# Moving the group-norm statistics from VectorE to ScalarE, and rebalancing depthwise taps, accumulation and output folding across TensorE, VectorE and GpSimd

A Trainium2 kernel in raw Bass, reviewed for correctness before it was run.

## The reference

~~~python
import numpy as np
import jax
import jax.numpy as jnp
def _softmax(x, axis=-1):
    return jax.nn.softmax(x, axis=axis)
def _gelu(x):
    return jax.nn.gelu(x, approximate=True)
def _silu(x):
    return jax.nn.silu(x)
def _sigmoid(x):
    return jax.nn.sigmoid(x)
def _layernorm(x, axis=-1, eps=1e-5):
    m = jnp.mean(x, axis=axis, keepdims=True)
    v = jnp.var(x, axis=axis, keepdims=True)
    return (x - m) / jnp.sqrt(v + eps)
def _scatter_add(tgt, idx, src, axis=0):
    return tgt.at[idx].add(src)
def _segment_sum(src, seg, n):
    return jax.ops.segment_sum(src, seg, n)
kernel_name = 'mk_conv_preact_d1_conv_nchw256_efd0a5'
def setup_inputs(seed: int = 0):
    np.random.seed(seed)
    _w = jnp.asarray
    def _rec_inputs():
        import jax
        import jax.numpy as jnp
        _gk = jax.random.key(seed)
        x = -0.0003957 + 1 * jax.random.normal(jax.random.fold_in(_gk, 1), (16, 256, 56, 56), jnp.float32)
        return x
    x = _rec_inputs()
    def _L0_conv_setup():
        import jax, jax.numpy as jnp
        import numpy as np
        OFFSETS8 = ((0, 1), (0, -1), (1, 0), (-1, 0), (1, 1), (1, -1), (-1, 1), (-1, -1))
        DIRS = 8
        key = jax.random.key(seed)
        k1, k2, k3, k4 = jax.random.split(key, 4)
        B, C, H, W = (16, 256, 56, 56)
        x = jax.random.normal(k1, (B, C, H, W), dtype=jnp.float32)
        dw_weight = jax.random.normal(k2, (C, 1, 3, 3), dtype=jnp.float32) * 0.1
        pw_weight = jax.random.normal(k3, (DIRS * C, C), dtype=jnp.float32) * 0.05
        pw_bias = jax.random.normal(k4, (DIRS * C,), dtype=jnp.float32) * 0.01
        return {'x': x, 'dw_weight': dw_weight, 'pw_weight': pw_weight, 'pw_bias': pw_bias}
    _L0_conv_all = _L0_conv_setup()
    _L0_conv_in = {k: v for k, v in _L0_conv_all.items() if k in ('dw_weight', 'pw_weight', 'pw_bias', )}
    del _L0_conv_all
    return {
        "x": x,
        "L0_conv_dw_weight": _L0_conv_in["dw_weight"],
        "L0_conv_pw_weight": _L0_conv_in["pw_weight"],
        "L0_conv_pw_bias": _L0_conv_in["pw_bias"],
    }
def reference(x, L0_conv_dw_weight, L0_conv_pw_weight, L0_conv_pw_bias):
    import jax
    import jax.numpy as jnp
    def _L0_conv_ref(x, dw_weight, pw_weight, pw_bias):
        import jax, jax.numpy as jnp
        import numpy as np
        OFFSETS8 = ((0, 1), (0, -1), (1, 0), (-1, 0), (1, 1), (1, -1), (-1, 1), (-1, -1))
        DIRS = 8
        B, C, H, W = x.shape
        h = jax.lax.conv_general_dilated(x, dw_weight, window_strides=(1, 1), padding=((1, 1), (1, 1)), dimension_numbers=('NCHW', 'OIHW', 'NCHW'), feature_group_count=C)
        h = jax.nn.gelu(h, approximate=False)
        maps = jnp.einsum('bchw,oc->bohw', h, pw_weight) + pw_bias[None, :, None, None]
        maps = maps.reshape(B, DIRS, C, H, W)
        out = jnp.zeros_like(x)
        for i, (dx, dy) in enumerate(OFFSETS8):
            diff = jnp.roll(x, shift=(dy, dx), axis=(-2, -1)) - x
            out = out + maps[:, i] * diff
        return out
    def _gn(v, G=32, eps=1e-5):
        B_, C_, H_, W_ = v.shape
        g = v.reshape(B_, G, C_ // G, H_, W_)
        m = jnp.mean(g, axis=(2, 3, 4), keepdims=True)
        s = jnp.var(g, axis=(2, 3, 4), keepdims=True)
        return ((g - m) / jnp.sqrt(s + eps)).reshape(v.shape)
    def _ln_c(v, eps=1e-6):
        m = jnp.mean(v, axis=1, keepdims=True)
        s = jnp.var(v, axis=1, keepdims=True)
        return (v - m) / jnp.sqrt(s + eps)
    def _ln_t(v, eps=1e-5):
        m = jnp.mean(v, axis=-1, keepdims=True)
        s = jnp.var(v, axis=-1, keepdims=True)
        return (v - m) / jnp.sqrt(s + eps)
    def _to_tokens(v):
        B_, C_, H_, W_ = v.shape
        return v.reshape(B_, C_, H_ * W_).transpose(0, 2, 1)
    def _from_tokens(t, like):
        B_, C_, H_, W_ = like.shape
        return t.transpose(0, 2, 1).reshape(B_, C_, H_, W_)
    x = x + _L0_conv_ref(_gn(x), L0_conv_dw_weight, L0_conv_pw_weight, L0_conv_pw_bias)
    return x
_drawn_inputs = setup_inputs
def setup_inputs(seed=0):
    import zlib
    import numpy as np
    out = dict(_drawn_inputs(seed))
    spreads = {}
    factors = {}
    for name, (base, spread) in spreads.items():
        noise = np.random.default_rng([zlib.crc32(name.encode()), seed]).standard_normal(out[name].shape)
        drawn = base * np.exp(spread * noise) if base else spread * noise
        out[name] = jnp.asarray(drawn.astype(out[name].dtype))
    for name, factor in factors.items():
        out[name] = (out[name] * factor).astype(out[name].dtype)
    return out
~~~

## The kernel before

This version passed the check below.

~~~python
import concourse.bass as bass
from concourse import mybir
from contextlib import ExitStack
def preact_directional_conv(nc, x, pw_t, pw_b, dw, out):
    F32, F32R = mybir.dt.float32, mybir.dt.float32r
    ALU, ACT, AX = mybir.AluOpType, mybir.ActivationFunctionType, mybir.AxisListType
    P = 128
    B, C, H, W = x.shape
    HALVES = C // P
    DIRS = 8
    ROWS = 8
    TILES = H // ROWS
    PX = ROWS * W
    HP, WP = H + 2, W + 2
    TR = ROWS + 2
    PLANE = HP * WP
    GROUP = 8
    EPS = 1e-5
    STEPS = 2 * TILES
    BODIES = B // 2
    BANK = 512
    E3 = (ROWS + 1) * WP
    E1 = ROWS * WP
    PAIRS = ((0, 1, 1, WP), (2, 3, 3, 1), (4, 7, 0, WP + 1), (6, 5, 2, WP - 1))
    NP = len(PAIRS)
    TAPS_PE = ((0, 1, 2, 3), (0, 1, 2, 3))
    TAPS_DVE = tuple(tuple(t for t in range(9) if t not in pe) for pe in TAPS_PE)
    ND = max(len(t) for t in TAPS_PE)
    def taps_before(n, g):
        return n * (len(TAPS_DVE[0]) + len(TAPS_DVE[1])) + sum(len(t) for t in TAPS_DVE[:g])
    PAIRS_BODY = STEPS * HALVES * NP
    GROUPS = [q % 3 for q in range(PAIRS_BODY - 1)] + [1]
    def last_user(q):
        p = q - 1
        while GROUPS[p % PAIRS_BODY] != GROUPS[q]:
            p -= 1
        return p
    x_src = x.rearrange("b (g p) h w -> b g p h w", p=P)
    out_dst = out.rearrange("b (g p) h w -> b p g (h w)", p=P)
    ctx = ExitStack()
    with ctx:
        def sb(name, shape, dt=F32):
            return ctx.enter_context(nc.sbuf_tensor(name, shape, dt))
        def sem(name):
            return ctx.enter_context(nc.semaphore(name))
        def window(base, dims):
            return bass.AP(base.tensor, base.offset, [list(base.ap[0])] + [list(d) for d in dims])
        GUARD = 2
        xpad_t = [sb(f"xpad{i}", [P, GUARD + HALVES * PLANE]) for i in range(2)]
        xpad = [t[:, GUARD:].rearrange("p (g r c) -> p g r c", g=HALVES, c=WP) for t in xpad_t]
        xn = [sb(f"xn{i}", [P, HALVES, TR, WP]) for i in range(2)]
        xhi = [sb(f"xhi{i}", [P, HALVES, TR, WP], F32R) for i in range(2)]
        xlo = [sb(f"xlo{i}", [P, HALVES, TR, WP], F32R) for i in range(2)]
        hid = [sb(f"hid{i}", [P, HALVES, PX]) for i in range(2)]
        hhi = [sb(f"hhi{i}", [P, HALVES, PX], F32R) for i in range(2)]
        hlo = [sb(f"hlo{i}", [P, HALVES, PX], F32R) for i in range(2)]
        ediff = [sb(f"ediff{i}", [P, 3 * E3 + E1]) for i in range(2)]
        acc = [sb(f"acc{i}", [P, 2, PX]) for i in range(2)]
        outb = [sb(f"outb{i}", [P, HALVES, PX]) for i in range(2)]
        w_raw = xpad_t[1][:, 0:HALVES * DIRS * C].rearrange("p (k m) -> p k m", k=HALVES)
        w_hi = sb("w_hi", [P, HALVES, DIRS * C], F32R)
        w_lo = sb("w_lo", [P, HALVES, DIRS * C], F32R)
        dw_f = sb("dw_f", [P, HALVES, 9])
        dw_hi = sb("dw_hi", [P, HALVES, 9], F32R)
        dw_lo = sb("dw_lo", [P, HALVES, 9])
        diag_hi = sb("diag_hi", [P, HALVES, ND, P], F32R)
        diag_lo = sb("diag_lo", [P, HALVES, ND, P], F32R)
        ident = sb("ident", [P, P])
        pb_f = sb("pb_f", [P, HALVES, DIRS])
        zeros = sb("zeros", [P, HALVES, 1, WP])
        neg_half = sb("neg_half", [P, HALVES])
        bn = sb("bn", [P, HALVES, TILES, 6])
        moments = sb("moments", [P, 32])
        mom_t = sb("mom_t", [P, 32])
        sums = sb("sums", [P, 4])
        mean_t = sb("mean_t", [P, 32])
        dev_t = sb("dev_t", [P, 32])
        devs_t = sb("devs_t", [P, 32])
        mean_b = sb("mean_b", [P, 32])
        devs_b = sb("devs_b", [P, 32])
        var_eps = sb("var_eps", [P, HALVES])
        neg_mean = sb("neg_mean", [P, HALVES])
        rstd = [sb(f"rstd{i}", [P, HALVES]) for i in range(2)]
        shift = [sb(f"shift{i}", [P, HALVES]) for i in range(2)]
        bias = [sb(f"bias{i}", [P, HALVES, DIRS]) for i in range(2)]
        psum = ctx.enter_context(nc.psum_tensor("psum", [P, 8, BANK], F32))
        def conv_bank(g):
            return psum[:, g, 0:PX]
        def maps(q):
            b = 2 + 2 * GROUPS[q % PAIRS_BODY]
            return psum[:, b:b + 2, 0:PX]
        weights_in = sem("weights_in")
        small_in = sem("small_in")
        x_in = [sem(f"x_in{i}") for i in range(2)]
        out_sent = [sem(f"out_sent{i}") for i in range(2)]
        consts = sem("consts")
        split = sem("split")
        taps_split = sem("taps_split")
        stat = sem("stat")
        scales = sem("scales")
        wraps = sem("wraps")
        xn_s = sem("xn_s")
        xhi_s = sem("xhi_s")
        xlo_s = sem("xlo_s")
        conv_s = sem("conv_s")
        tap_s = sem("tap_s")
        gelu_s = sem("gelu_s")
        hhi_s = sem("hhi_s")
        hlo_s = sem("hlo_s")
        ediff_s = sem("ediff_s")
        maps_s = sem("maps_s")
        biased_s = sem("biased_s")
        prod_s = sem("prod_s")
        acc_s = sem("acc_s")
        fold_s = sem("fold_s")
        final_s = sem("final_s")
        PROD0, ACC0, FINAL0, SENT0 = NP, NP - 1, HALVES, 16
        STAT = HALVES * TILES + 14
        CONSTS = 7
        block = ctx.enter_context(nc.Block())
        def loop(engine, body):
            with engine.Fori(0, BODIES - 1) as i:
                body(i * STEPS, i * 2, False)
            body((BODIES - 1) * STEPS, (BODIES - 1) * 2, True)
        @block.sync
        def _(sp):
            def load_image(b, par):
                for g in range(HALVES):
                    sp.dma_start(xpad[par][:, g, 1:H + 1, 1:W + 1], x_src[b, g]).then_inc(x_in[par], 16)
            load_image(0, 0)
            for par in range(2):
                sp.sem_inc(out_sent[par], SENT0)
            sp.dma_start(dw_f[:], dw.rearrange("(g p) t -> p g t", p=P)).then_inc(small_in, 16)
            sp.dma_start(pb_f[:], pw_b).then_inc(small_in, 16)
            sp.dma_start(w_raw, pw_t.rearrange("(k p) m -> p k m", p=P)).then_inc(weights_in, 16)
            sp.wait_ge(split, 2)
            def body(n0, b0, last):
                for nl in range(STEPS):
                    t, par = nl % TILES, (nl // TILES) % 2
                    if t == 0 and not (last and nl):
                        sp.wait_ge(final_s, n0 * 2 + nl * 2 + FINAL0)
                        load_image(b0 + par + 1, 1 - par)
                    sp.wait_ge(final_s, n0 * 2 + (nl * 2 + 2 + FINAL0))
                    sp.dma_start(out_dst[b0 + par, :, :, t * PX:(t + 1) * PX],
                                 outb[nl % 2][:]).then_inc(out_sent[nl % 2], 16)
            loop(sp, body)
            for par in range(2):
                sp.wait_ge(out_sent[par], 16 * B * TILES // 2 + SENT0)
        @block.gpsimd
        def _(pool):
            nc.gpsimd.memset(ident[:], 0.0).then_inc(consts, 1)
            pool.wait_ge(consts, 1)
            nc.gpsimd.affine_select(out=ident[:], in_=ident[:], compare_op=ALU.not_equal, fill=1.0, base=0,
                                    pattern=[[-1, P]], channel_multiplier=1).then_inc(consts, 1)
            nc.gpsimd.memset(neg_half[:], -0.5).then_inc(consts, 1)
            nc.gpsimd.memset(zeros[:], 0.0).then_inc(consts, 1)
            nc.gpsimd.memset(xpad_t[0][:, 0:GUARD], 0.0).then_inc(consts, 1)
            for par in range(2):
                nc.gpsimd.memset(xn[par][:], 0.0).then_inc(consts, 1)
            pool.sem_inc(final_s, FINAL0)
            def norm_scales(j, par):
                pool.wait_ge(stat, j * STAT + STAT)
                nc.gpsimd.tensor_tensor(rstd[par][:], var_eps[:], neg_half[:], ALU.pow).then_inc(scales, 1)
                pool.wait_ge(scales, j * 3 + 1)
                nc.gpsimd.tensor_tensor(shift[par][:], neg_mean[:], rstd[par][:], ALU.mult).then_inc(scales, 1)
                nc.gpsimd.tensor_tensor(bias[par][:], pb_f[:], window(rstd[par][:], [[1, HALVES], [0, DIRS]]),
                                        ALU.mult).then_inc(scales, 1)
            def split_x(n, nl):
                par = nl % 2
                pool.wait_ge(xhi_s, n + 1)
                nc.gpsimd.tensor_tensor(xlo[par][:], xn[par][:], xhi[par][:].bitcast(F32),
                                        ALU.subtract).then_inc(xlo_s, 1)
            def split_h(n, nl):
                par = nl % 2
                pool.wait_ge(hhi_s, n + 1)
                nc.gpsimd.tensor_tensor(hlo[par][:], hid[par][:], hhi[par][:].bitcast(F32),
                                        ALU.subtract).then_inc(hlo_s, 1)
            def differences(n, nl, b, g):
                t, par = nl % TILES, (nl // TILES) % 2
                top = GUARD + g * PLANE + t * ROWS * WP
                above = xpad_t[par][:, top - 1:top]
                center = xpad_t[par][:, top + WP:top + WP + 1]
                left = xpad_t[par][:, top + WP - 1:top + WP]
                if t == 0 and g == 0:
                    pool.wait_ge(wraps, b * 4 + 4)
                pool.wait_ge(prod_s, n * 2 * NP + (g * NP - NP + PROD0))
                nc.gpsimd.tensor_tensor(
                    window(ediff[g][:, 0:1], [[E3, 3], [1, E3]]), window(above, [[1, 3], [1, E3]]),
                    window(center, [[0, 3], [1, E3]]), ALU.subtract).then_inc(ediff_s, 1)
                nc.gpsimd.tensor_tensor(
                    ediff[g][:, 3 * E3:], window(left, [[1, E1]]), window(center, [[1, E1]]),
                    ALU.subtract).then_inc(ediff_s, 1)
            def finish(n, nl, g):
                t, par = nl % TILES, (nl // TILES) % 2
                if g == 0:
                    pool.wait_ge(out_sent[nl % 2], (n - nl) * 8 + (16 * (nl // 2) + SENT0))
                pool.wait_ge(acc_s, n * 2 * (NP - 1) + (g + 1) * (NP - 1) + ACC0)
                o = outb[nl % 2][:, g, :]
                nc.gpsimd.tensor_tensor(o, acc[g][:, 0, :], acc[g][:, 1, :], ALU.subtract).then_inc(fold_s, 1)
                pool.wait_ge(fold_s, n * 2 + g + 1)
                o = o.rearrange("p (r c) -> p r c", c=W)
                nc.gpsimd.tensor_tensor(o, o, xpad[par][:, g, t * ROWS + 1:(t + 1) * ROWS + 1, 1:W + 1],
                                        ALU.add).then_inc(final_s, 1)
            pool.wait_ge(consts, CONSTS)
            pool.wait_ge(small_in, 32)
            norm_scales(0, 0)
            split_x(0, 0)
            split_x(1, 1)
            differences(0, 0, 0, 0)
            pool.wait_ge(split, 2)
            nc.gpsimd.memset(xpad_t[1][:, 0:GUARD], 0.0).then_inc(consts, 1)
            pool.wait_ge(consts, CONSTS + 1)
            split_h(0, 0)
            split_x(2, 2)
            def body(n0, b0, last):
                for nl in range(STEPS):
                    t, par, n = nl % TILES, nl // TILES, n0 + nl
                    for g in range(HALVES):
                        if g == 0:
                            differences(n, nl, b0 + par, 1)
                            if not (last and nl + 1 >= STEPS):
                                split_h(n + 1, nl + 1)
                        else:
                            if not (last and nl + 1 >= STEPS):
                                differences(n + 1, nl + 1, b0 + (nl + 1) // TILES, 0)
                            if not (last and nl + 3 >= STEPS):
                                split_x(n + 3, nl + 3)
                            if t == 3 and not (last and par):
                                norm_scales(b0 + par + 1, 1 - par)
                        finish(n, nl, g)
            loop(pool, body)
        @block.scalar
        def _(act):
            def wrap(b, par):
                act.wait_ge(x_in[par], (b - par) * 16 + 32)
                v = xpad[par]
                nc.scalar.copy(v[:, :, 1:H + 1, 0:1], v[:, :, 1:H + 1, W:W + 1]).then_inc(wraps, 1)
                nc.scalar.copy(v[:, :, 1:H + 1, W + 1:WP], v[:, :, 1:H + 1, 1:2]).then_inc(wraps, 1)
                act.wait_ge(wraps, b * 4 + 2)
                nc.scalar.copy(v[:, :, 0:1, :], v[:, :, H:H + 1, :]).then_inc(wraps, 1)
                nc.scalar.copy(v[:, :, H + 1:HP, :], v[:, :, 1:2, :]).then_inc(wraps, 1)
            def normalise(nl, b):
                t, par, ip = nl % TILES, nl % 2, (nl // TILES) % 2
                r0, r1 = (1 if t == 0 else 0), (TR - 1 if t == TILES - 1 else TR)
                if t == 0:
                    nc.scalar.copy(xn[par][:, :, 0:1, :], zeros[:]).then_inc(xn_s, 1)
                    act.wait_ge(scales, b * 3 + 3)
                if t == TILES - 1:
                    nc.scalar.copy(xn[par][:, :, TR - 1:TR, :], zeros[:]).then_inc(xn_s, 1)
                for g in range(HALVES):
                    nc.scalar.activation(
                        xn[par][:, g, r0:r1, 1:W + 1], xpad[ip][:, g, t * ROWS + r0:t * ROWS + r1, 1:W + 1],
                        ACT.Identity, bias=shift[ip][:, g:g + 1], scale=rstd[ip][:, g:g + 1]).then_inc(xn_s, 1)
            def split_x_hi(nl, b):
                t, par = nl % TILES, nl % 2
                act.wait_ge(xn_s, b * (2 * TILES + 2) + (2 * (t + 1) + 1 + (t == TILES - 1)))
                nc.scalar.copy(xhi[par][:], xn[par][:]).then_inc(xhi_s, 1)
            def gelu(n, nl, g):
                act.wait_ge(tap_s, taps_before(n, g + 1))
                nc.scalar.activation(hid[nl % 2][:, g, :], conv_bank(g), ACT.Gelu).then_inc(gelu_s, 1)
            def split_h_hi(n, nl):
                act.wait_ge(gelu_s, n * 2 + 2)
                nc.scalar.copy(hhi[nl % 2][:], hid[nl % 2][:]).then_inc(hhi_s, 1)
            def add_bias(n0, q, k):
                ip, g = (q // (2 * NP * TILES)) % 2, (q // NP) % 2
                for side in range(2):
                    d = PAIRS[k][side]
                    act.wait_ge(maps_s, n0 * (4 * NP) + (2 * q + side + 1))
                    m = maps(q)[:, side, :]
                    nc.scalar.activation(m, m, ACT.Identity, bias=bias[ip][:, g, d:d + 1],
                                         scale=rstd[ip][:, g:g + 1]).then_inc(biased_s, 1)
            wrap(0, 0)
            act.wait_ge(consts, CONSTS)
            normalise(0, 0)
            split_x_hi(0, 0)
            normalise(1, 0)
            split_x_hi(1, 0)
            gelu(0, 0, 0)
            gelu(0, 0, 1)
            split_h_hi(0, 0)
            normalise(2, 0)
            split_x_hi(2, 0)
            gelu(1, 1, 0)
            def body(n0, b0, last):
                for nl in range(STEPS):
                    t, par, n = nl % TILES, nl // TILES, n0 + nl
                    more = lambda k: not (last and nl + k >= STEPS)
                    b3 = b0 + (nl + 3) // TILES
                    q = nl * 2 * NP
                    add_bias(n0, q, 0)
                    if more(1):
                        gelu(n + 1, nl + 1, 1)
                    add_bias(n0, q + 1, 1)
                    if more(1):
                        split_h_hi(n + 1, nl + 1)
                    add_bias(n0, q + 2, 2)
                    if more(3):
                        normalise(nl + 3, b3)
                    add_bias(n0, q + 3, 3)
                    if more(3):
                        split_x_hi(nl + 3, b3)
                    add_bias(n0, q + 4, 0)
                    if more(2):
                        gelu(n + 2, nl + 2, 0)
                    add_bias(n0, q + 5, 1)
                    if t == 2 and not (last and par):
                        wrap(b0 + par + 1, 1 - par)
                    add_bias(n0, q + 6, 2)
                    add_bias(n0, q + 7, 3)
            loop(act, body)
        @block.vector
        def _(dve):
            def image_stats(b, par, first, count):
                for c in range(first, first + count):
                    g, t = divmod(c, TILES)
                    if c == 0:
                        dve.wait_ge(x_in[par], (b - par) * 16 + 32)
                    nc.vector.bn_stats(bn[:, g, t, :], xpad[par][:, g, 1 + t * ROWS:1 + (t + 1) * ROWS, 1:W + 1]
                                       ).then_inc(stat, 1)
            def group_stats(b):
                done = [HALVES * TILES]
                def then(ins):
                    ins.then_inc(stat, 1)
                    done[0] += 1
                def wait():
                    dve.wait_ge(stat, b * STAT + done[0])
                by8 = lambda v: v.rearrange("p (a e) -> p a e", e=GROUP)
                wide = lambda v: window(v, [[1, 32 // GROUP], [0, GROUP]])
                wait()
                then(nc.vector.memset(moments[:, 2 * HALVES:], 0.0))
                for g in range(HALVES):
                    then(nc.vector.bn_aggr(moments[:, 2 * g:2 * g + 2], bn[:, g, :, :].rearrange("p t s -> p (t s)")))
                wait()
                then(nc.vector.transpose(mom_t[:], moments[:]))
                wait()
                then(nc.vector.reduce_sum(sums[:], by8(mom_t[:]), axis=AX.X))
                wait()
                then(nc.vector.tensor_scalar(by8(mean_t[:]), wide(sums[:]), 1.0 / GROUP, None, ALU.mult))
                wait()
                then(nc.vector.tensor_tensor(dev_t[:], mom_t[:], mean_t[:], ALU.subtract))
                wait()
                then(nc.vector.tensor_tensor(dev_t[:], dev_t[:], dev_t[:], ALU.mult))
                wait()
                then(nc.vector.reduce_sum(sums[:], by8(dev_t[:]), axis=AX.X))
                wait()
                then(nc.vector.tensor_scalar(by8(devs_t[:]), wide(sums[:]), 1.0 / GROUP, None, ALU.mult))
                wait()
                then(nc.vector.transpose(mean_b[:], mean_t[:]))
                then(nc.vector.transpose(devs_b[:], devs_t[:]))
                wait()
                then(nc.vector.scalar_tensor_tensor(var_eps[:], mean_b[:, 1:4:2], EPS, devs_b[:, 0:3:2],
                                                    ALU.add, ALU.add))
                then(nc.vector.tensor_scalar(neg_mean[:], mean_b[:, 0:3:2], -1.0, None, ALU.mult))
            def multiply(n0, q, k):
                m, g = q // NP, (q // NP) % 2
                if k == 0:
                    dve.wait_ge(ediff_s, n0 * 4 + (2 * m + 2))
                    dve.wait_ge(final_s, n0 * 2 + (m - 1 + FINAL0))
                dve.wait_ge(biased_s, n0 * (4 * NP) + (2 * q + 2))
                _, _, e, step = PAIRS[k]
                diff = window(ediff[g][:, e * E3 + 1:e * E3 + 2], [[step, 2], [WP, ROWS], [1, W]])
                a = maps(q).rearrange("p s (r c) -> p s r c", c=W)
                to = acc[g][:].rearrange("p s (r c) -> p s r c", c=W) if k == 0 else a
                nc.vector.tensor_tensor(to, a, diff, ALU.mult).then_inc(prod_s, 1)
            def accumulate(n0, q, k):
                m, g = q // NP, (q // NP) % 2
                dve.wait_ge(prod_s, n0 * (2 * NP) + (q + 1 + PROD0))
                if k > 1:
                    dve.wait_ge(acc_s, n0 * 2 * (NP - 1) + (m * (NP - 1) + k - 1 + ACC0))
                nc.vector.tensor_tensor(acc[g][:], maps(q), acc[g][:], ALU.add).then_inc(acc_s, 1)
            def tap(n, nl, g, j):
                if j >= len(TAPS_DVE[g]):
                    return
                ky, kx = divmod(TAPS_DVE[g][j], 3)
                if j == 0:
                    dve.wait_ge(conv_s, n * 2 + (g + 1))
                else:
                    dve.wait_ge(tap_s, taps_before(n, g) + j)
                bank = conv_bank(g).rearrange("p (r c) -> p r c", c=W)
                nc.vector.scalar_tensor_tensor(
                    bank, xn[nl % 2][:, g, ky:ky + ROWS, kx:kx + W], dw_f[:, g, TAPS_DVE[g][j]:TAPS_DVE[g][j] + 1],
                    bank, ALU.mult, ALU.add).then_inc(tap_s, 1)
            image_stats(0, 0, 0, HALVES * TILES)
            group_stats(0)
            dve.wait_ge(small_in, 32)
            nc.vector.tensor_copy(dw_hi[:], dw_f[:]).then_inc(taps_split, 1)
            dve.wait_ge(taps_split, 1)
            nc.vector.tensor_tensor(dw_lo[:], dw_f[:], dw_hi[:].bitcast(F32), ALU.subtract).then_inc(taps_split, 1)
            dve.wait_ge(taps_split, 2)
            dve.wait_ge(consts, 2)
            for g in range(HALVES):
                for j, t in enumerate(TAPS_PE[g]):
                    for diag, w in ((diag_hi, dw_hi[:].bitcast(F32)), (diag_lo, dw_lo[:])):
                        nc.vector.tensor_scalar(diag[:, g, j, :], ident[:], w[:, g, t:t + 1], None,
                                                ALU.mult).then_inc(taps_split, 1)
            dve.wait_ge(weights_in, 16)
            nc.vector.tensor_copy(w_hi[:], w_raw).then_inc(split, 1)
            dve.wait_ge(split, 1)
            nc.vector.tensor_tensor(w_lo[:], w_raw, w_hi[:].bitcast(F32), ALU.subtract).then_inc(split, 1)
            dve.sem_inc(prod_s, PROD0)
            dve.sem_inc(acc_s, ACC0)
            for n in range(2):
                for g in range(HALVES):
                    for j in range(9):
                        tap(n, n, g, j)
            MEASURE = {(1, 1): 3, (2, 0): 4, (2, 1): 4, (3, 0): 3}
            def body(n0, b0, last):
                for nl in range(STEPS):
                    t, par, n = nl % TILES, nl // TILES, n0 + nl
                    first = 0
                    for g in range(HALVES):
                        q = (nl * 2 + g) * NP
                        taps = not (last and nl + 2 >= STEPS)
                        def beside(j):
                            if taps:
                                tap(n + 2, nl + 2, g, j)
                        measure = MEASURE.get((t, g), 0) if not (last and par) else 0
                        done = sum(v for k, v in MEASURE.items() if k < (t, g))
                        multiply(n0, q, 0)
                        if measure:
                            image_stats(b0 + par + 1, 1 - par, done, measure)
                        multiply(n0, q + 1, 1)
                        beside(0)
                        accumulate(n0, q + 1, 1)
                        beside(1)
                        multiply(n0, q + 2, 2)
                        beside(2)
                        accumulate(n0, q + 2, 2)
                        beside(3)
                        multiply(n0, q + 3, 3)
                        beside(4)
                        accumulate(n0, q + 3, 3)
                        for j in range(5, 9):
                            beside(j)
                        if (t, g) == (3, 0) and not (last and par):
                            group_stats(b0 + par + 1)
            loop(dve, body)
        @block.tensor
        def _(pe):
            def conv(n, nl, g):
                par, bank = nl % 2, conv_bank(g)
                pe.wait_ge(xhi_s, n + 1)
                if not (isinstance(n, int) and n == 0):
                    pe.wait_ge(gelu_s, n * 2 + (g - 1))
                def products(diag, xs, start, stop):
                    for j, t in enumerate(TAPS_PE[g]):
                        ky, kx = divmod(t, 3)
                        last = nc.tensor.matmul(bank, diag[:, g, j, :], xs[par][:, g, ky:ky + ROWS, kx:kx + W],
                                                start=start and j == 0, stop=stop and j == len(TAPS_PE[g]) - 1)
                    return last
                products(diag_hi, xhi, True, False)
                products(diag_lo, xhi, False, False)
                pe.wait_ge(xlo_s, n + 1)
                products(diag_hi, xlo, False, True).then_inc(conv_s, 1)
            def pointwise(n0, n, nl, q, k):
                par, g = nl % 2, (q // NP) % 2
                p = last_user(q)
                if p % NP == 0:
                    pe.wait_ge(prod_s, n0 * (2 * NP) + (p + 1 + PROD0))
                else:
                    pe.wait_ge(acc_s, n0 * 2 * (NP - 1) + ((p // NP) * (NP - 1) + p % NP + ACC0))
                if g == 0 and k == 0:
                    pe.wait_ge(hhi_s, n + 1)
                for side in range(2):
                    col = PAIRS[k][side] * C + g * P
                    steps = [(w, hhi, kk) for kk in range(HALVES) for w in (w_hi, w_lo)]
                    steps += [(w_hi, hlo, kk) for kk in range(HALVES)]
                    for s, (w, h, kk) in enumerate(steps):
                        if g == 0 and k == 0 and side == 0 and s == 2 * HALVES:
                            pe.wait_ge(hlo_s, n + 1)
                        last = nc.tensor.matmul(maps(q)[:, side, :], w[:, kk, col:col + P], h[par][:, kk, :],
                                                start=s == 0, stop=s == len(steps) - 1)
                    last.then_inc(maps_s, 1)
            pe.wait_ge(taps_split, 2 + 2 * sum(len(t) for t in TAPS_PE))
            for n in range(2):
                for g in range(HALVES):
                    conv(n, n, g)
            pe.wait_ge(split, 2)
            def body(n0, b0, last):
                for nl in range(STEPS):
                    n = n0 + nl
                    for g in range(HALVES):
                        q = (nl * 2 + g) * NP
                        pointwise(n0, n, nl, q, 0)
                        if not (last and nl + 2 >= STEPS):
                            conv(n + 2, nl + 2, g)
                        for k in range(1, NP):
                            pointwise(n0, n, nl, q + k, k)
            loop(pe, body)
def kernel(x, L0_conv_dw_weight, L0_conv_pw_weight, L0_conv_pw_bias):
    import numpy as np
    import concourse.bacc as bacc
    from concourse.bass_utils import run_bass_kernel_spmd
    x = np.ascontiguousarray(x)
    arrays = {
        "x": x,
        "pw_t": np.ascontiguousarray(np.asarray(L0_conv_pw_weight).T),
        "pw_b": np.ascontiguousarray(np.asarray(L0_conv_pw_bias).reshape(8, -1, 128).transpose(2, 1, 0)),
        "dw": np.ascontiguousarray(L0_conv_dw_weight).reshape(x.shape[1], 9),
    }
    nc = bacc.Bacc("TRN2", target_bir_lowering=False, num_devices=1)
    args = {k: nc.dram_tensor(k, a.shape, mybir.dt.from_np(a.dtype), kind="ExternalInput").ap()
            for k, a in arrays.items()}
    out = nc.dram_tensor("out", x.shape, mybir.dt.float32, kind="ExternalOutput").ap()
    preact_directional_conv(nc, out=out, **args)
    r = run_bass_kernel_spmd(nc, [arrays], core_ids=[0])
    return r.results[0]["out"]
~~~

## The change

The change redistributes work in the pre-activation directional convolution. Image statistics leave VectorE's `bn_stats`: ScalarE now takes a mean pass and a centred-square pass, using `accum_out` on 14-row slices. One depthwise tap per half moves from TensorE to VectorE. For half 1, the last direction pair's product goes to a `spare` buffer that GpSimd adds in. GpSimd then finishes both halves of a tile at once, one step behind, with `acc` double-buffered by step parity.

~~~diff
--- before.py
+++ after.py
@@ -18,17 +18,22 @@
     EPS = 1e-5
     STEPS = 2 * TILES
     BODIES = B // 2
     BANK = 512
+    SLICES = 4
+    SROWS = H // SLICES
     E3 = (ROWS + 1) * WP
     E1 = ROWS * WP
     PAIRS = ((0, 1, 1, WP), (2, 3, 3, 1), (4, 7, 0, WP + 1), (6, 5, 2, WP - 1))
     NP = len(PAIRS)
-    TAPS_PE = ((0, 1, 2, 3), (0, 1, 2, 3))
+    TAPS_PE = ((0, 1, 2), (0, 1, 2))
     TAPS_DVE = tuple(tuple(t for t in range(9) if t not in pe) for pe in TAPS_PE)
     ND = max(len(t) for t in TAPS_PE)
     def taps_before(n, g):
         return n * (len(TAPS_DVE[0]) + len(TAPS_DVE[1])) + sum(len(t) for t in TAPS_DVE[:g])
+    SPARED = (0, 1)
+    ADDS = tuple(NP - 1 - sp for sp in SPARED)
+    ACCS = sum(ADDS)
     PAIRS_BODY = STEPS * HALVES * NP
     GROUPS = [q % 3 for q in range(PAIRS_BODY - 1)] + [1]
     def last_user(q):
         p = q - 1
@@ -54,9 +59,10 @@
         hid = [sb(f"hid{i}", [P, HALVES, PX]) for i in range(2)]
         hhi = [sb(f"hhi{i}", [P, HALVES, PX], F32R) for i in range(2)]
         hlo = [sb(f"hlo{i}", [P, HALVES, PX], F32R) for i in range(2)]
         ediff = [sb(f"ediff{i}", [P, 3 * E3 + E1]) for i in range(2)]
-        acc = [sb(f"acc{i}", [P, 2, PX]) for i in range(2)]
+        acc = [sb(f"acc{i}", [P, HALVES, 2, PX]) for i in range(2)]
+        spare = sb("spare", [P, 2, PX])
         outb = [sb(f"outb{i}", [P, HALVES, PX]) for i in range(2)]
         w_raw = xpad_t[1][:, 0:HALVES * DIRS * C].rearrange("p (k m) -> p k m", k=HALVES)
         w_hi = sb("w_hi", [P, HALVES, DIRS * C], F32R)
         w_lo = sb("w_lo", [P, HALVES, DIRS * C], F32R)
@@ -68,9 +74,13 @@
         ident = sb("ident", [P, P])
         pb_f = sb("pb_f", [P, HALVES, DIRS])
         zeros = sb("zeros", [P, HALVES, 1, WP])
         neg_half = sb("neg_half", [P, HALVES])
-        bn = sb("bn", [P, HALVES, TILES, 6])
+        squares_out = sb("squares_out", [P, SROWS, W])
+        part_sums = sb("part_sums", [P, HALVES, SLICES])
+        part_neg = sb("part_neg", [P, HALVES, SLICES])
+        part_sq = sb("part_sq", [P, HALVES, SLICES])
+        neg_mean_c = sb("neg_mean_c", [P, HALVES])
         moments = sb("moments", [P, 32])
         mom_t = sb("mom_t", [P, 32])
         sums = sb("sums", [P, 4])
         mean_t = sb("mean_t", [P, 32])
@@ -90,13 +100,14 @@
             b = 2 + 2 * GROUPS[q % PAIRS_BODY]
             return psum[:, b:b + 2, 0:PX]
         weights_in = sem("weights_in")
         small_in = sem("small_in")
-        x_in = [sem(f"x_in{i}") for i in range(2)]
+        x_in = [[sem(f"x_in{i}{g}") for g in range(HALVES)] for i in range(2)]
         out_sent = [sem(f"out_sent{i}") for i in range(2)]
         consts = sem("consts")
         split = sem("split")
         taps_split = sem("taps_split")
+        measure = sem("measure")
         stat = sem("stat")
         scales = sem("scales")
         wraps = sem("wraps")
         xn_s = sem("xn_s")
@@ -111,13 +122,18 @@
         maps_s = sem("maps_s")
         biased_s = sem("biased_s")
         prod_s = sem("prod_s")
         acc_s = sem("acc_s")
+        spare_s = sem("spare_s")
         fold_s = sem("fold_s")
         final_s = sem("final_s")
-        PROD0, ACC0, FINAL0, SENT0 = NP, NP - 1, HALVES, 16
-        STAT = HALVES * TILES + 14
-        CONSTS = 7
+        PROD0, ACC0, SPARE0, FOLD0, FINAL0, SENT0 = 2 * NP, ACCS, 1, 2, 1, 16
+        MEASURES = 2 * HALVES * SLICES + HALVES
+        STAT = 14
+        CONSTS = 8
+        assert sum(SPARED) <= 1
+        def added(n0, nl, g):
+            return n0 * ACCS + (nl * ACCS + sum(ADDS[:g]) + ACC0)
         block = ctx.enter_context(nc.Block())
         def loop(engine, body):
             with engine.Fori(0, BODIES - 1) as i:
                 body(i * STEPS, i * 2, False)
@@ -125,9 +141,9 @@
         @block.sync
         def _(sp):
             def load_image(b, par):
                 for g in range(HALVES):
-                    sp.dma_start(xpad[par][:, g, 1:H + 1, 1:W + 1], x_src[b, g]).then_inc(x_in[par], 16)
+                    sp.dma_start(xpad[par][:, g, 1:H + 1, 1:W + 1], x_src[b, g]).then_inc(x_in[par][g], 16)
             load_image(0, 0)
             for par in range(2):
                 sp.sem_inc(out_sent[par], SENT0)
             sp.dma_start(dw_f[:], dw.rearrange("(g p) t -> p g t", p=P)).then_inc(small_in, 16)
@@ -137,11 +153,11 @@
             def body(n0, b0, last):
                 for nl in range(STEPS):
                     t, par = nl % TILES, (nl // TILES) % 2
                     if t == 0 and not (last and nl):
-                        sp.wait_ge(final_s, n0 * 2 + nl * 2 + FINAL0)
+                        sp.wait_ge(final_s, n0 + (nl + FINAL0))
                         load_image(b0 + par + 1, 1 - par)
-                    sp.wait_ge(final_s, n0 * 2 + (nl * 2 + 2 + FINAL0))
+                    sp.wait_ge(final_s, n0 + (nl + 1 + FINAL0))
                     sp.dma_start(out_dst[b0 + par, :, :, t * PX:(t + 1) * PX],
                                  outb[nl % 2][:]).then_inc(out_sent[nl % 2], 16)
             loop(sp, body)
             for par in range(2):
@@ -153,12 +169,15 @@
             nc.gpsimd.affine_select(out=ident[:], in_=ident[:], compare_op=ALU.not_equal, fill=1.0, base=0,
                                     pattern=[[-1, P]], channel_multiplier=1).then_inc(consts, 1)
             nc.gpsimd.memset(neg_half[:], -0.5).then_inc(consts, 1)
             nc.gpsimd.memset(zeros[:], 0.0).then_inc(consts, 1)
+            nc.gpsimd.memset(moments[:], 0.0).then_inc(consts, 1)
             nc.gpsimd.memset(xpad_t[0][:, 0:GUARD], 0.0).then_inc(consts, 1)
             for par in range(2):
                 nc.gpsimd.memset(xn[par][:], 0.0).then_inc(consts, 1)
             pool.sem_inc(final_s, FINAL0)
+            pool.sem_inc(fold_s, FOLD0)
+            pool.sem_inc(spare_s, SPARE0)
             def norm_scales(j, par):
                 pool.wait_ge(stat, j * STAT + STAT)
                 nc.gpsimd.tensor_tensor(rstd[par][:], var_eps[:], neg_half[:], ALU.pow).then_inc(scales, 1)
                 pool.wait_ge(scales, j * 3 + 1)
@@ -189,18 +208,24 @@
                     window(center, [[0, 3], [1, E3]]), ALU.subtract).then_inc(ediff_s, 1)
                 nc.gpsimd.tensor_tensor(
                     ediff[g][:, 3 * E3:], window(left, [[1, E1]]), window(center, [[1, E1]]),
                     ALU.subtract).then_inc(ediff_s, 1)
-            def finish(n, nl, g):
-                t, par = nl % TILES, (nl // TILES) % 2
-                if g == 0:
-                    pool.wait_ge(out_sent[nl % 2], (n - nl) * 8 + (16 * (nl // 2) + SENT0))
-                pool.wait_ge(acc_s, n * 2 * (NP - 1) + (g + 1) * (NP - 1) + ACC0)
-                o = outb[nl % 2][:, g, :]
-                nc.gpsimd.tensor_tensor(o, acc[g][:, 0, :], acc[g][:, 1, :], ALU.subtract).then_inc(fold_s, 1)
-                pool.wait_ge(fold_s, n * 2 + g + 1)
-                o = o.rearrange("p (r c) -> p r c", c=W)
-                nc.gpsimd.tensor_tensor(o, o, xpad[par][:, g, t * ROWS + 1:(t + 1) * ROWS + 1, 1:W + 1],
+            def finish(n, nl):
+                t, par, ip = nl % TILES, nl % 2, (nl // TILES) % 2
+                a, o = acc[par], outb[par]
+                for g in range(HALVES):
+                    if SPARED[g]:
+                        pool.wait_ge(prod_s, n * 2 * NP + ((g + 1) * NP + PROD0))
+                        pool.wait_ge(acc_s, added(n, 0, g) + ADDS[g])
+                        nc.gpsimd.tensor_tensor(a[:, g], a[:, g], spare[:], ALU.add).then_inc(spare_s, 1)
+                pool.wait_ge(acc_s, added(n, 1, 0))
+                if any(SPARED):
+                    pool.wait_ge(spare_s, n + (1 + SPARE0))
+                pool.wait_ge(out_sent[par], (n - nl) * 8 + (16 * (nl // 2) + SENT0))
+                nc.gpsimd.tensor_tensor(o[:], a[:, :, 0, :], a[:, :, 1, :], ALU.subtract).then_inc(fold_s, 1)
+                pool.wait_ge(fold_s, n + (1 + FOLD0))
+                o = o[:].rearrange("p g (r c) -> p g r c", c=W)
+                nc.gpsimd.tensor_tensor(o, o, xpad[ip][:, :, t * ROWS + 1:(t + 1) * ROWS + 1, 1:W + 1],
                                         ALU.add).then_inc(final_s, 1)
             pool.wait_ge(consts, CONSTS)
             pool.wait_ge(small_in, 32)
             norm_scales(0, 0)
@@ -211,35 +236,64 @@
             nc.gpsimd.memset(xpad_t[1][:, 0:GUARD], 0.0).then_inc(consts, 1)
             pool.wait_ge(consts, CONSTS + 1)
             split_h(0, 0)
             split_x(2, 2)
+            def slot(n, nl, b0, last):
+                t, b = nl % TILES, b0 + nl // TILES
+                more = lambda k: not (last and nl + k >= STEPS)
+                differences(n, nl, b, 1)
+                if nl:
+                    finish(n - 1, nl - 1)
+                if t == 4 and more(TILES):
+                    norm_scales(b + 1, 1 - (nl // TILES) % 2)
+                if more(1):
+                    split_h(n + 1, nl + 1)
+                    differences(n + 1, nl + 1, b0 + (nl + 1) // TILES, 0)
+                if more(3):
+                    split_x(n + 3, nl + 3)
+            slot(0, 0, 0, False)
             def body(n0, b0, last):
-                for nl in range(STEPS):
-                    t, par, n = nl % TILES, nl // TILES, n0 + nl
-                    for g in range(HALVES):
-                        if g == 0:
-                            differences(n, nl, b0 + par, 1)
-                            if not (last and nl + 1 >= STEPS):
-                                split_h(n + 1, nl + 1)
-                        else:
-                            if not (last and nl + 1 >= STEPS):
-                                differences(n + 1, nl + 1, b0 + (nl + 1) // TILES, 0)
-                            if not (last and nl + 3 >= STEPS):
-                                split_x(n + 3, nl + 3)
-                            if t == 3 and not (last and par):
-                                norm_scales(b0 + par + 1, 1 - par)
-                        finish(n, nl, g)
+                for nl in range(1, STEPS + (not last)):
+                    slot(n0 + nl, nl, b0, last)
+                if last:
+                    finish(n0 + STEPS - 1, STEPS - 1)
             loop(pool, body)
         @block.scalar
         def _(act):
             def wrap(b, par):
-                act.wait_ge(x_in[par], (b - par) * 16 + 32)
+                for g in range(HALVES):
+                    act.wait_ge(x_in[par][g], (b - par) * 8 + 16)
                 v = xpad[par]
                 nc.scalar.copy(v[:, :, 1:H + 1, 0:1], v[:, :, 1:H + 1, W:W + 1]).then_inc(wraps, 1)
                 nc.scalar.copy(v[:, :, 1:H + 1, W + 1:WP], v[:, :, 1:H + 1, 1:2]).then_inc(wraps, 1)
                 act.wait_ge(wraps, b * 4 + 2)
                 nc.scalar.copy(v[:, :, 0:1, :], v[:, :, H:H + 1, :]).then_inc(wraps, 1)
                 nc.scalar.copy(v[:, :, H + 1:HP, :], v[:, :, 1:2, :]).then_inc(wraps, 1)
+            def rows_of(par, g, c):
+                return xpad[par][:, g, 1 + c * SROWS:1 + (c + 1) * SROWS, 1:W + 1]
+            def measure_step(b, par, i):
+                n = HALVES * SLICES
+                if i < n:
+                    g, c = divmod(i, SLICES)
+                    if c == 0:
+                        act.wait_ge(x_in[par][g], (b - par) * 8 + 16)
+                    if i == 0 and not (isinstance(b, int) and b == 0):
+                        act.wait_ge(stat, b * STAT)
+                    elif i:
+                        act.wait_ge(measure, b * MEASURES + i)
+                    nc.scalar.activation(squares_out[:], rows_of(par, g, c), ACT.Copy,
+                                         accum_out=part_sums[:, g, c:c + 1]).then_inc(measure, 1)
+                elif i < n + 2:
+                    g = i - n
+                    act.wait_ge(measure, b * MEASURES + n)
+                    nc.scalar.activation(part_neg[:, g, :], part_sums[:, g, :], ACT.Copy, scale=-1.0 / (H * W),
+                                         accum_out=neg_mean_c[:, g:g + 1]).then_inc(measure, 1)
+                else:
+                    g, c = divmod(i - n - 2, SLICES)
+                    act.wait_ge(measure, b * MEASURES + i)
+                    nc.scalar.activation(squares_out[:], rows_of(par, g, c), ACT.Square,
+                                         bias=neg_mean_c[:, g:g + 1],
+                                         accum_out=part_sq[:, g, c:c + 1]).then_inc(measure, 1)
             def normalise(nl, b):
                 t, par, ip = nl % TILES, nl % 2, (nl // TILES) % 2
                 r0, r1 = (1 if t == 0 else 0), (TR - 1 if t == TILES - 1 else TR)
                 if t == 0:
@@ -268,8 +322,12 @@
                     act.wait_ge(maps_s, n0 * (4 * NP) + (2 * q + side + 1))
                     m = maps(q)[:, side, :]
                     nc.scalar.activation(m, m, ACT.Identity, bias=bias[ip][:, g, d:d + 1],
                                          scale=rstd[ip][:, g:g + 1]).then_inc(biased_s, 1)
+            MEASURE_AT = [(t, g, k) for t in (1, 2, 3) for g in range(HALVES) for k in range(NP)]
+            MEASURE_AT = MEASURE_AT[NP:][:MEASURES]
+            for i in range(MEASURES):
+                measure_step(0, 0, i)
             wrap(0, 0)
             act.wait_ge(consts, CONSTS)
             normalise(0, 0)
             split_x_hi(0, 0)
@@ -286,51 +344,56 @@
                     t, par, n = nl % TILES, nl // TILES, n0 + nl
                     more = lambda k: not (last and nl + k >= STEPS)
                     b3 = b0 + (nl + 3) // TILES
                     q = nl * 2 * NP
+                    def beside(g, k):
+                        if (t, g, k) in MEASURE_AT and not (last and par):
+                            measure_step(b0 + par + 1, 1 - par, MEASURE_AT.index((t, g, k)))
                     add_bias(n0, q, 0)
+                    beside(0, 0)
                     if more(1):
                         gelu(n + 1, nl + 1, 1)
                     add_bias(n0, q + 1, 1)
+                    beside(0, 1)
                     if more(1):
                         split_h_hi(n + 1, nl + 1)
                     add_bias(n0, q + 2, 2)
+                    beside(0, 2)
                     if more(3):
                         normalise(nl + 3, b3)
                     add_bias(n0, q + 3, 3)
+                    beside(0, 3)
                     if more(3):
                         split_x_hi(nl + 3, b3)
                     add_bias(n0, q + 4, 0)
+                    beside(1, 0)
                     if more(2):
                         gelu(n + 2, nl + 2, 0)
                     add_bias(n0, q + 5, 1)
+                    beside(1, 1)
                     if t == 2 and not (last and par):
                         wrap(b0 + par + 1, 1 - par)
                     add_bias(n0, q + 6, 2)
+                    beside(1, 2)
                     add_bias(n0, q + 7, 3)
+                    beside(1, 3)
             loop(act, body)
         @block.vector
         def _(dve):
-            def image_stats(b, par, first, count):
-                for c in range(first, first + count):
-                    g, t = divmod(c, TILES)
-                    if c == 0:
-                        dve.wait_ge(x_in[par], (b - par) * 16 + 32)
-                    nc.vector.bn_stats(bn[:, g, t, :], xpad[par][:, g, 1 + t * ROWS:1 + (t + 1) * ROWS, 1:W + 1]
-                                       ).then_inc(stat, 1)
             def group_stats(b):
-                done = [HALVES * TILES]
+                done = [0]
                 def then(ins):
                     ins.then_inc(stat, 1)
                     done[0] += 1
                 def wait():
                     dve.wait_ge(stat, b * STAT + done[0])
                 by8 = lambda v: v.rearrange("p (a e) -> p a e", e=GROUP)
                 wide = lambda v: window(v, [[1, 32 // GROUP], [0, GROUP]])
-                wait()
-                then(nc.vector.memset(moments[:, 2 * HALVES:], 0.0))
-                for g in range(HALVES):
-                    then(nc.vector.bn_aggr(moments[:, 2 * g:2 * g + 2], bn[:, g, :, :].rearrange("p t s -> p (t s)")))
+                dve.wait_ge(measure, b * MEASURES + MEASURES)
+                then(nc.vector.reduce_sum(sums[:, 0:HALVES], part_sq[:], axis=AX.X))
+                then(nc.vector.tensor_scalar(moments[:, 0:3:2], neg_mean_c[:], -1.0, None, ALU.mult))
+                wait()
+                then(nc.vector.tensor_scalar(moments[:, 1:4:2], sums[:, 0:HALVES], 1.0 / (H * W), None, ALU.mult))
                 wait()
                 then(nc.vector.transpose(mom_t[:], moments[:]))
                 wait()
                 then(nc.vector.reduce_sum(sums[:], by8(mom_t[:]), axis=AX.X))
@@ -351,24 +414,32 @@
                 then(nc.vector.scalar_tensor_tensor(var_eps[:], mean_b[:, 1:4:2], EPS, devs_b[:, 0:3:2],
                                                     ALU.add, ALU.add))
                 then(nc.vector.tensor_scalar(neg_mean[:], mean_b[:, 0:3:2], -1.0, None, ALU.mult))
             def multiply(n0, q, k):
-                m, g = q // NP, (q // NP) % 2
+                nl, g = divmod(q // NP, 2)
                 if k == 0:
-                    dve.wait_ge(ediff_s, n0 * 4 + (2 * m + 2))
-                    dve.wait_ge(final_s, n0 * 2 + (m - 1 + FINAL0))
+                    dve.wait_ge(ediff_s, n0 * 4 + (4 * nl + 2 * g + 2))
+                    if g == 0:
+                        dve.wait_ge(fold_s, n0 + (nl - 1 + FOLD0))
+                to = acc[nl % 2][:, g] if k == 0 else maps(q)
+                if k == NP - 1 and SPARED[g]:
+                    dve.wait_ge(spare_s, n0 + (nl + SPARE0))
+                    to = spare[:]
                 dve.wait_ge(biased_s, n0 * (4 * NP) + (2 * q + 2))
                 _, _, e, step = PAIRS[k]
                 diff = window(ediff[g][:, e * E3 + 1:e * E3 + 2], [[step, 2], [WP, ROWS], [1, W]])
-                a = maps(q).rearrange("p s (r c) -> p s r c", c=W)
-                to = acc[g][:].rearrange("p s (r c) -> p s r c", c=W) if k == 0 else a
-                nc.vector.tensor_tensor(to, a, diff, ALU.mult).then_inc(prod_s, 1)
+                nc.vector.tensor_tensor(to.rearrange("p s (r c) -> p s r c", c=W),
+                                        maps(q).rearrange("p s (r c) -> p s r c", c=W), diff,
+                                        ALU.mult).then_inc(prod_s, 1)
             def accumulate(n0, q, k):
-                m, g = q // NP, (q // NP) % 2
+                nl, g = divmod(q // NP, 2)
+                if k > ADDS[g]:
+                    return
                 dve.wait_ge(prod_s, n0 * (2 * NP) + (q + 1 + PROD0))
                 if k > 1:
-                    dve.wait_ge(acc_s, n0 * 2 * (NP - 1) + (m * (NP - 1) + k - 1 + ACC0))
-                nc.vector.tensor_tensor(acc[g][:], maps(q), acc[g][:], ALU.add).then_inc(acc_s, 1)
+                    dve.wait_ge(acc_s, added(n0, nl, g) + (k - 1))
+                a = acc[nl % 2][:, g]
+                nc.vector.tensor_tensor(a, maps(q), a, ALU.add).then_inc(acc_s, 1)
             def tap(n, nl, g, j):
                 if j >= len(TAPS_DVE[g]):
                     return
                 ky, kx = divmod(TAPS_DVE[g][j], 3)
@@ -379,10 +450,8 @@
                 bank = conv_bank(g).rearrange("p (r c) -> p r c", c=W)
                 nc.vector.scalar_tensor_tensor(
                     bank, xn[nl % 2][:, g, ky:ky + ROWS, kx:kx + W], dw_f[:, g, TAPS_DVE[g][j]:TAPS_DVE[g][j] + 1],
                     bank, ALU.mult, ALU.add).then_inc(tap_s, 1)
-            image_stats(0, 0, 0, HALVES * TILES)
-            group_stats(0)
             dve.wait_ge(small_in, 32)
             nc.vector.tensor_copy(dw_hi[:], dw_f[:]).then_inc(taps_split, 1)
             dve.wait_ge(taps_split, 1)
             nc.vector.tensor_tensor(dw_lo[:], dw_f[:], dw_hi[:].bitcast(F32), ALU.subtract).then_inc(taps_split, 1)
@@ -396,30 +465,26 @@
             dve.wait_ge(weights_in, 16)
             nc.vector.tensor_copy(w_hi[:], w_raw).then_inc(split, 1)
             dve.wait_ge(split, 1)
             nc.vector.tensor_tensor(w_lo[:], w_raw, w_hi[:].bitcast(F32), ALU.subtract).then_inc(split, 1)
+            dve.wait_ge(consts, CONSTS)
+            group_stats(0)
             dve.sem_inc(prod_s, PROD0)
             dve.sem_inc(acc_s, ACC0)
             for n in range(2):
                 for g in range(HALVES):
                     for j in range(9):
                         tap(n, n, g, j)
-            MEASURE = {(1, 1): 3, (2, 0): 4, (2, 1): 4, (3, 0): 3}
             def body(n0, b0, last):
                 for nl in range(STEPS):
                     t, par, n = nl % TILES, nl // TILES, n0 + nl
-                    first = 0
                     for g in range(HALVES):
                         q = (nl * 2 + g) * NP
                         taps = not (last and nl + 2 >= STEPS)
                         def beside(j):
                             if taps:
                                 tap(n + 2, nl + 2, g, j)
-                        measure = MEASURE.get((t, g), 0) if not (last and par) else 0
-                        done = sum(v for k, v in MEASURE.items() if k < (t, g))
                         multiply(n0, q, 0)
-                        if measure:
-                            image_stats(b0 + par + 1, 1 - par, done, measure)
                         multiply(n0, q + 1, 1)
                         beside(0)
                         accumulate(n0, q + 1, 1)
                         beside(1)
@@ -431,9 +496,9 @@
                         beside(4)
                         accumulate(n0, q + 3, 3)
                         for j in range(5, 9):
                             beside(j)
-                        if (t, g) == (3, 0) and not (last and par):
+                        if (t, g) == (3, 1) and not (last and par):
                             group_stats(b0 + par + 1)
             loop(dve, body)
         @block.tensor
         def _(pe):
@@ -454,12 +519,13 @@
                 products(diag_hi, xlo, False, True).then_inc(conv_s, 1)
             def pointwise(n0, n, nl, q, k):
                 par, g = nl % 2, (q // NP) % 2
                 p = last_user(q)
-                if p % NP == 0:
+                pl, pg, pk = p // (2 * NP), (p // NP) % 2, p % NP
+                if 0 < pk <= ADDS[pg]:
+                    pe.wait_ge(acc_s, added(n0, pl, pg) + pk)
+                else:
                     pe.wait_ge(prod_s, n0 * (2 * NP) + (p + 1 + PROD0))
-                else:
-                    pe.wait_ge(acc_s, n0 * 2 * (NP - 1) + ((p // NP) * (NP - 1) + p % NP + ACC0))
                 if g == 0 and k == 0:
                     pe.wait_ge(hhi_s, n + 1)
                 for side in range(2):
                     col = PAIRS[k][side] * C + g * P
~~~

## The check

The check is the build for the chip, then a run in the instruction-level simulator with its race detector on. The run must end, and the outputs must be finite and agree with the reference within bounds. The ways it can end:

A. it passes
B. a data race: two accesses to the same memory (SBUF, PSUM or DRAM) that nothing orders, a PSUM bank conflict among them
C. a semaphore race: a wait that different increments can meet, or an increment or clear that is not ordered with a wait and can change what the wait sees
D. deadlock or hang: instructions wait on each other for ever, whether the build finds the cycle, the simulator stops, or the run times out
E. NaN or inf turns up in an output or on the way
F. wrong values: finite, but they differ from the reference by more than the check allows
G. a read of memory that was never written or still holds another tile's data, or an access out of bounds
H. the build refuses the kernel: no space, an operand or instruction that the hardware rules do not allow, or a check of the builder such as low-precision accumulation
I. the chip stops the program with an error

## The review, before the run

**Accumulators `acc` and `spare` (highest risk).** VectorE writes `acc[nl % 2]`, and GpSimd's `finish` reads it one slot later.
- `fold_s` starts at 2 and gains 1 per step, so it reads n+3 after step n's fold. `multiply` waits for `n0 + (nl - 1 + FOLD0)` = n+1, which is the fold of step n-2, the last reader of that parity. The wait sits at g=0, and g=1 follows it on the same engine.
- `spare_s` starts at 1 and reads n+2 after step n's add. The k=3 multiply for half 1 waits for n+1, which is step n-1's add.
- `finish(n)` waits `prod_s` ≥ 8n+16 (start 8, eight products per step) and `acc_s` ≥ 5n+10 (start 5, five adds per step). Both mean that step n is complete.
- The spare add is waited on (n+2) before the fold.

**PSUM release to TensorE.** `ADDS` = (3, 2), so half 1's k=3 has no accumulate. `0 < pk <= ADDS[pg]` sends that case to `prod_s`.
- At the body edge, q=0 has p=-4 and waits `prod_s` ≥ 5 at n0=0.
- q=1 has p=-1 (pk=3, pg=1) and waits `prod_s` ≥ 8.
- q=2 has p=-2 and waits `acc_s` = -5+3+5+2 = 5.
- The seeds 8 and 5 satisfy all three. q=111 (p=109) waits for that block's first accumulate, which does not depend on q=111.

**Deadlock.** Slot n runs `differences(n,1)`, `finish(n-1)`, optional `norm_scales`, `split_h(n+1)`, `differences(n+1,0)`, `split_x(n+3)`.
- Of VectorE, the first two need only step n-1.
- The spare wait in step n needs `finish(n-1)`, which precedes everything in the slot that depends on step n.
- At t=4, ScalarE's `normalise(nl+3)` needs `norm_scales`. That call stands before `split_h` and needs `group_stats` from the end of (3,1).
- The start-up chain measure, `group_stats(0)`, `norm_scales`, `normalise`, conv, taps has no back edge.

**Loop trips on GpSimd.** `slot(0,0,0,False)` is peeled. The non-last bodies run nl=1..14 and the last runs 1..13 plus a final `finish`, so all 112 steps finish once. nl=14 gives t=0, buffer 0 and the right parities. `(n - nl) * 8` in `finish` still equals 8·n0, so the `out_sent` counts hold.

**Image buffer reuse.** At t=0 sync waits `n0 + (nl + FINAL0)` = n+1, which is `finish(n-1)`, the delayed last reader. The output DMA waits n+2.

**Statistics.** `MEASURES` = 18 matches 8+2+8, and `MEASURE_AT` has 18 places, (1,1,0) through (3,1,1).
- Each step that reuses `squares_out` waits for the earlier ones.
- The next image's first step waits `stat` ≥ 14b, after VectorE has read `part_sq` and `neg_mean_c`.
- `group_stats` makes exactly 14 increments.
- `x_in[par][g]` receives 16 per image, and `(b - par) * 8 + 16` matches. One semaphore per half also avoids the mixed counts of DMAs in flight described in the Trainium skill's "DMA: Bandwidth & Descriptors".
- `moments` is zeroed by GpSimd as one of the first eight `consts` increments, and VectorE waits for `CONSTS`.

**Numerics.** `neg_mean_c` is minus the channel mean, Square with that bias gives centred squares, and division by 3136 gives the variance. Columns 0..3 keep the old mean/variance layout. The fold remains side 0 minus side 1 plus x.

**Taps.** TensorE does 0–2 and VectorE 3–8. `taps_split` reaches 2+12=14, and `taps_before` uses 12 per step.

**Space and shapes.** SBUF comes to about 189,000 bytes per partition, under the 208 KiB the Trainium skill's "SBUF — State Buffer" gives as usable. The new GpSimd add has three free dimensions, as VectorE's existing multiply does.

**Least trust.** `accum_out` on a [128, 14, 56] input must sum both free dimensions into [128, 1] and overwrite the target. The Trainium skill's "ScalarE: Activation LUTs" confirms an accumulator output but not the builder's shape check. Nothing in the code contradicts that use.

Chances: A 0.80, B 0.06, C 0.02, D 0.03, E 0.01, F 0.03, G 0.01, H 0.04, I 0.00.

Forecast: A.

## The result

The version passed the check.

## Why

The version passed. That run covers the build, the race detector and the comparison with the reference. No earlier try and no run with a part left out is shown, so each slip named below is reasoned from the code and not run.

**`acc` by step parity.** GpSimd now folds a step one slot later, while VectorE is already on the next step. `multiply` with k=0, g=0 waits `fold_s` for `n0 + (nl - 1 + FOLD0)`, which is n+1. Starting at 2, `fold_s` reads n+1 once step n-2 is folded, and step n-2 is the last reader of that parity. If `acc` had stayed single-buffered with this wait, step n could have overwritten sums that the fold of step n-1 still had to read.

**`spare`.** There is one buffer. The k=3 multiply of half 1 waits for `n0 + (nl + SPARE0)`, which is n+1 and is reached by step n-1's add on GpSimd. That add sits in `finish(n-1)`, before anything in the slot that needs step n. In the other direction, `finish(n)` waits `prod_s` ≥ 8n+16 and `acc_s` ≥ 5n+10. VectorE reaches both values only when step n is complete.

**PSUM release.** Half 1 now has two accumulates, so its k=3 pair is released by the product: `if 0 < pk <= ADDS[pg]:` picks `acc_s`, and all other cases use `prod_s`.

Suppose the old rule had stayed, with `acc_s` for every k other than 0. At the first body's q=1, `last_user` gives p=-1, and the wait would be -5+3+5+3 = 6 against a seed of 5. In code order TensorE's wait stands before the matmuls of q=1. VectorE's first accumulate stands after the product of q=1, which needs those matmuls. TensorE would wait for VectorE and VectorE for TensorE. The new rule waits `prod_s` ≥ 8, which the seed meets.

**`ediff`.** `differences` keeps its formula `g * NP - NP + PROD0`, while `PROD0` grew from 4 to 8. For g=0 it asks for 8n+4, which is the count after step n-1's half-0 products. For g=1 it asks for 8n+8, all of step n-1. Seed and formula moved together.

**Image and output reuse.** `final_s` now rises once per step from 1. The load at t=0 waits `n0 + (nl + FINAL0)`, which is `finish(n-1)`, the delayed last reader of the old image. The store waits one more. Had the factor 2 stayed on these waits, the stores would have fallen behind until `out_sent` held GpSimd and nothing moved.

**The loop turned by one slot.** `slot(0, 0, 0, False)` is peeled. Seven bodies run nl=1..14, the last runs 1..13, and a final `finish` follows: 112 steps, each finished once.

**Statistics.** ScalarE makes 8+2+8 = 18 increments, and `MEASURE_AT` keeps 18 places. Within one image each rewrite of `squares_out` has a `measure` wait. The next image's first step waits `act.wait_ge(stat, b * STAT)` instead; `group_stats` itself waited for all 18 `measure` increments, so the earlier passes are done and VectorE has read `part_sq` and `neg_mean_c` by then. `group_stats` makes 14 increments. GpSimd zeroes all of `moments` under `CONSTS`, so the transpose reads no unwritten column.

The pass shows that the builder takes `accum_out` on these shapes and that the values agree with the reference. It does not show how wide the error margin is, or whether the rebalancing saves time.

## On a chip

The activations' rounding and the real timing stay open for a run on a chip. In addition, the compute instructions on ScalarE, VectorE and GpSimd each increment a semaphore, and the Trainium skill's "VectorE: DVE Perf Modes" warns that semaphore increments at a high rate from one engine can deadlock another on trn2, and that dense completion increments from several engines should be spaced. This rests on that page and on the code; no chip run is shown.

## The review in hindsight

The forecast was right. The deciding step was to turn each changed semaphore into a count at one step: n+1 for `fold_s` and `spare_s`, 8n+16 for `prod_s`, 5n+10 for `acc_s`. Each count was then matched to the last reader or writer of the buffer. Working q=0, 1 and 2 with their negative p closed the body edge, where the changed release rule was most exposed.

There is one gap. The review never works out the `prod_s` wait in `differences`, although `PROD0` in that line changed from 4 to 8 and it alone protects `ediff` from an early overwrite. The count is right, 8n+4 and 8n+8, but the review left it open. It also says nothing about `xn` being rewritten three steps ahead. There the order comes from `gelu(n + 1, nl + 1, 1)` standing before `normalise(nl + 3, b3)` on ScalarE, with a wait on the now longer tap count.

The point it trusted least, `accum_out` over two free dimensions, was something the printed code and pages could not settle, and the run settled it for the build and the simulator.

## What to carry to other kernels

When a consumer moves one step later, recount every wait that guards what it reads or writes: the accumulators, the image buffer, the output store, and the seeds of their semaphores. When an operation is removed for some cases only, find everything that used its completion as a release, and test the first trip, where the previous user is a negative index met only by the seed. When a seed constant changes, check the unchanged lines that use it as well.
